# A change to a kernel

A Trainium2 kernel in Tile. Each change is traced through the code before it is run; then its result is given, and at the end why.

## The inputs

The reference program's inputs, by name, type and shape:

~~~text
x: float32 [6250, 64]
src: int32 [200000]
dst: int32 [200000]
edge_attr_64: float32 [200000, 64]
edge_weight1: float32 [200000, 1]
L0_gnn_Wa: float32 [64, 64]
L0_gnn_att_w: float32 [128, 1]
L0_gnn_Wg: float32 [64, 64]
L0_gnn_gate_w: float32 [192, 1]
L1_gnn_eng: float32 [64]
L1_gnn_enb: float32 [64]
L1_gnn_eW1: float32 [64, 256]
L1_gnn_eb1: float32 [256]
L1_gnn_eW2: float32 [256, 64]
L1_gnn_eb2: float32 [64]
L1_gnn_Wq: float32 [3, 64, 64]
L1_gnn_bq: float32 [3, 64]
L1_gnn_Wkn: float32 [3, 64, 64]
L1_gnn_bkn: float32 [3, 64]
L1_gnn_Wke: float32 [3, 64, 64]
L1_gnn_bke: float32 [3, 64]
L1_gnn_Wvn: float32 [3, 64, 64]
L1_gnn_bvn: float32 [3, 64]
L1_gnn_Wve: float32 [3, 64, 64]
L1_gnn_bve: float32 [3, 64]
L1_gnn_Wself: float32 [3, 64, 64]
L1_gnn_bself: float32 [3, 64]
L1_gnn_Wih: float32 [3, 64, 64]
L1_gnn_bih: float32 [3, 64]
L1_gnn_Whh: float32 [3, 64, 64]
L1_gnn_bhh: float32 [3, 64]
L1_gnn_Wout: float32 [3, 64, 64]
L1_gnn_bout: float32 [3, 64]
L1_gnn_n1g: float32 [3, 64]
L1_gnn_n1b: float32 [3, 64]
L1_gnn_n2g: float32 [3, 64]
L1_gnn_n2b: float32 [3, 64]
L1_gnn_mW1: float32 [3, 64, 256]
L1_gnn_mb1: float32 [3, 256]
L1_gnn_mW2: float32 [3, 256, 64]
L1_gnn_mb2: float32 [3, 64]
L1_gnn_ng: float32 [64]
L1_gnn_nb: float32 [64]
~~~

## The kernel

This version passes the check below. Parts that the changes do not touch are left out, as marked.

~~~python
from contextlib import ExitStack
import concourse.bass as bass
import concourse.tile as tile
from concourse import bass_isa, mybir
from concourse.bass import ds
from concourse.masks import make_identity
from concourse._compat import with_exitstack
F32 = mybir.dt.float32
BF = mybir.dt.bfloat16
I32 = mybir.dt.int32
AF = mybir.ActivationFunctionType
ALU = mybir.AluOpType
AX = mybir.AxisListType
P = 128
D = 64
H = 8
HD = D // H
N = 6250
NB = 49
NP = NB * P
E = 200000
EC = 1568
EP = P * EC
EL = E - (P - 1) * EC
TT = 32
IT = EP // (P * TT)
ITF = E // (P * TT)
PL = (E - ITF * P * TT) // TT
RC = 16
K = 8
GB = 7
W0 = 132
W1 = 128
CB = 4
NEG = -3.0e38
SLOPE = 0.01
EPS = 1e-5
CAPS = (50, 45, 43, 41, 40, 40, 39, 38, 38, 37, 37, 36, 36, 36, 35, 35, 35, 34, 34, 34, 33, 33, 33, 32, 32,
        32, 32, 31, 31, 31, 30, 30, 30, 29, 29, 29, 29, 28, 28, 27, 27, 27, 26, 26, 25, 25, 24, 23, 21)
LB = NB - 1
LN = N - LB * P
SPARE = P - LN
ORDER = (1, LB, 0) + tuple(range(2, LB))
CAPE = tuple(c + c % 2 for c in CAPS)
FIRST = tuple(sum(CAPS[:b]) for b in range(NB + 1))
SLOTS = FIRST[NB]
SUB = 4
SW = EC // SUB
R = 16
TOP = 512
V = 72
F0 = 131
FO = 66
CH = 24
GUESS = float(0x5F1FFFF9)
K1, K2 = 0.703952253, 2.38924456
KC = 1.0 / (0.5 * K1 * (1 + 3.2e-7)) ** 2
F16 = mybir.dt.float16
def bcast_rows(ap, n, parts):
    return bass.AP(tensor=ap.tensor, offset=ap.offset, ap=[[0, parts], [1, n]])
def cuts(c, last=False):
    if last:
        k = (c - 6) // 2 * 2
        return [(0, k), (k, c)]
    n = -(-c // CH)
    w = 2 * -(-c // (2 * n))
    return [(k, min(k + w, c)) for k in range(0, c, w)]
@with_exitstack
def gnn_resnorm(ctx: ExitStack, tc: tile.TileContext, ins: dict, out: bass.AP):
    nc = tc.nc
    PSUM = bass.MemoryType.PSUM
    const = ctx.enter_context(tc.tile_pool(name="fconst", bufs=1))
    keep = ctx.enter_context(tc.tile_pool(name="fkeep", bufs=1))
    dram = ctx.enter_context(tc.tile_pool(name="fdram", bufs=1, space=bass.MemoryType.DRAM))
    meta_d = dram.tile([EP, 2], I32, name="meta_d")
    t0_d = dram.tile([NP, F0], F32, name="ft0_d")
    own_d = dram.tile([NP, FO], F32, name="own_d")
    left_i = const.tile([P, SW], I32, name="left_i")
    nc.gpsimd.iota(left_i, pattern=[[-1, SW]], base=TOP, channel_multiplier=0)
    row_i = const.tile([P, 168], I32, name="frow_i")
    nc.gpsimd.iota(row_i, pattern=[[1, 168]], base=0, channel_multiplier=0)
    part_i = const.tile([P, P], I32, name="fpart_i")
    nc.gpsimd.iota(part_i, pattern=[[0, P]], base=0, channel_multiplier=1)
    ident = const.tile([P, P], F32, name="fident")
    make_identity(nc, ident)
    row_f = const.tile([P, P], F32, name="frow_f")
    nc.vector.tensor_copy(row_f, row_i[:, :P])
    norm_c = const.tile([P, 2, 2], F32, name="norm_c")
# ... lines 89 to 91 left out
    ones = const.tile([P, P], F32, name="fones")
    nc.vector.memset(ones, 1.0)
    st_i = keep.tile([P, NB], I32, name="st_i")
    id_i = keep.tile([P, NB], I32, name="id_i")
    off = keep.tile([P, NB], F32, name="off")
    end = keep.tile([P, NB], F32, name="end")
    has = keep.tile([P, NB], F32, name="fhas")
    hash_ = keep.tile([P, NB], F32, name="hash")
    rdeg = keep.tile([P, NB], F32, name="rdeg")
    flag = keep.tile([P, 1], I32, name="flag")
    with tc.tile_pool(name="hd", bufs=1) as hd, tc.tile_pool(name="hd2", bufs=2) as hd2, \
            tc.tile_pool(name="hd_ps", bufs=1, space=PSUM) as hps, tc.tile_pool(name="hd_ps2", bufs=3, space=PSUM) as hps2:
        di = hd.tile([P, EC], I32, name="fdi")
        dnx = hd.tile([P, 1], I32, name="dnx")
        nc.vector.memset(di[96:P, EL:], N)
        nc.vector.memset(dnx, N)
        def load(t, a):
            nc.sync.dma_start(t[0:96, :], a[: 96 * EC].rearrange("(p c) -> p c", c=EC))
            nc.sync.dma_start(t[96 : P - 1, :], a[96 * EC : (P - 1) * EC].rearrange("(p c) -> p c", c=EC))
            nc.sync.dma_start(t[P - 1 : P, :EL], a[(P - 1) * EC :].unsqueeze(0))
# ... lines 112 to 115 left out
        meta = hd.tile([P, EC, 2], I32, name="fmeta")
        with tc.tile_pool(name="fraw", bufs=1) as raw:
            sr = raw.tile([P, EC], I32, name="fsr")
            wr = raw.tile([P, EC], I32, name="fwr")
# ... lines 120 to 126 left out
        wcat = hd.tile([P, 132], F32, name="fwcat")
# ... lines 128 to 133 left out
        av = hd.tile([P, 2, D], F32, name="fav")
        nc.sync.dma_start(av.rearrange("p a d -> p (a d)"), bcast_rows(ins["L0_gnn_att_w"], 2 * D, P))
        xs = hd.tile([P, NB, D], F32, name="xs")
        own = hd.tile([P, NB, FO], F32, name="fown")
# ... lines 138 to 141 left out
        row_h = hd.tile([P, 168], F16, name="frow_h")
        nc.vector.tensor_copy(row_h, row_i)
        part_f = hd.tile([P, P], F32, name="fpart_f")
        nc.vector.tensor_copy(part_f, part_i)
        before = hd.tile([P, P], F32, name="fbefore")
        nc.vector.tensor_tensor(before, part_f, row_f, ALU.is_lt)
        befm_h = hd.tile([P, P], BF, name="befm_h")
        nc.vector.tensor_scalar(befm_h, before, -1.0, None, ALU.add)
        ones_h = hd.tile([P, P], BF, name="ones_h")
        nc.vector.memset(ones_h, 1.0)
        shift = hd.tile([NB, NB], F32, name="shift")
        nc.vector.scalar_tensor_tensor(shift, part_f[:NB, :NB], 1.0, row_f[:NB, :NB], op0=ALU.add, op1=ALU.is_equal)
        vrow = hd.tile([P, V], F16, name="vrow")
        nc.vector.tensor_scalar(vrow, row_f[:, :V], -1.0, float(V - 1), ALU.mult, ALU.add)
        real_i = hd.tile([P, NB], I32, name="real_i")
        nc.gpsimd.iota(real_i, pattern=[[P, NB]], base=0, channel_multiplier=1)
        real = hd.tile([P, NB], F32, name="real")
        nc.vector.tensor_scalar(real, real_i, float(N), None, ALU.is_lt)
        left = hd.tile([P, 1, SW], F32, name="left")
        nc.vector.tensor_copy(left[:, 0, :], left_i)
        nc.vector.memset(left[:, :, 0:1], 0.0)
        capt = hd.tile([P, NB], F32, name="capt")
        limt = hd.tile([P, NB], F32, name="limt")
# ... lines 165 to 175 left out
        spare = hd.tile([P, 2], F32, name="spare")
        nc.vector.tensor_scalar(spare[:, 0:1], part_f[:, 0:1], float(LN), None, ALU.is_ge)
        nc.vector.tensor_scalar(spare[:, 1:2], part_f[:, 0:1], float(LN), None, ALU.is_lt)
        lend = hd.tile([P, P], F32, name="lend")
        nc.vector.scalar_tensor_tensor(lend, part_f, float(LN), row_f, op0=ALU.add, op1=ALU.is_equal)
        step = hd.tile([P, SUB, SW], F32, name="step")
        sf = step.rearrange("p s c -> p (s c)")
        key = hd.tile([P, SUB, SW], F32, name="key")
# ... lines 184 to 186 left out
        nc.vector.scalar_tensor_tensor(key, step, 1.0, left.to_broadcast([P, SUB, SW]), op0=ALU.min, op1=ALU.mult)
        at = hd.tile([P, SUB, R + 1], F32, name="fat")
        nc.vector.memset(at[:, :, 0:1], float(TOP))
        lo_i = hd.tile([P, 2, SUB], I32, name="flo_i")
        nc.vector.tensor_single_scalar(lo_i[:, 0, :], d4[:, :, 0], P - 1, ALU.bitwise_and)
        nc.vector.tensor_single_scalar(lo_i[:, 1, :], d4[:, :, 0], 7, ALU.logical_shift_right)
        lo_h = hd.tile([P, 2, SUB], F16, name="flo_h")
        nc.vector.tensor_scalar(lo_h[:, 0, :], lo_i[:, 0, :], float(R), None, ALU.add)
        nc.vector.tensor_copy(lo_h[:, 1, :], lo_i[:, 1, :])
        ohl = hd.tile([P, SUB, P + 2 * R], F16, name="fohl")
        ohh = hd.tile([P, SUB, NB], F16, name="fohh")
# ... lines 198 to 201 left out
        cnt_h = hd.tile([P, SUB, R], F16, name="cnt_h")
        lw = hd.tile([P, SUB, R, NB], F16, name="flw")
        pd = hps.tile([NB, 512], F32, name="fpd")
# ... lines 205 to 215 left out
        degt = hd.tile([NB, 2 * P], F32, name="degt")
        nc.vector.memset(degt[:, P + R :], 0.0)
        nc.vector.tensor_copy(degt[:, : P + R], pd[:, : P + R])
        pn = hps.tile([P, 512], F32, name="fpn")
        nc.tensor.matmul(pn[:, :NB], degt[:, :P], ident[:NB, :NB], start=True, stop=False)
        nc.tensor.matmul(pn[:, :NB], degt[:, P:], shift, start=False, stop=True)
        deg = hd.tile([P, NB], F32, name="fdeg")
        nc.vector.tensor_tensor(deg, pn[:, :NB], real, ALU.mult)
        dm = hd.tile([P, NB], F16, name="fdm")
        nc.vector.tensor_scalar(dm, deg, float(V - 1), None, ALU.min)
        oh = hd.tile([P, NB, V], BF, name="foh")
        tsb = hd.tile([P, V, NB], F32, name="tsb")
        for c in range(7):
# ... lines 229 to 231 left out
            pt = hps2.tile([P, 512], F32, name="fpt")
            nc.tensor.matmul(pt[:, : 7 * V], ones_h, oh[:, bs, :].rearrange("p b v -> p (b v)"), start=True, stop=True)
            nc.scalar.copy(tsb[:, :, bs], pt[:, : 7 * V].rearrange("p (b v) -> p v b", b=7))
        ssb = hd.tile([P, V, NB], F32, name="ssb")
        tf = tsb.rearrange("p v b -> p (v b)")
        nc.vector.tensor_tensor_scan(ssb.rearrange("p v b -> p (v b)"), tf, tf, 0.0, ALU.add, ALU.max)
        rank = hd.tile([P, NB], F32, name="frank")
        for c in range(7):
            pt = hps2.tile([P, 512], F32, name="fpt")
# ... lines 241 to 244 left out
            sel = hd2.tile([P, 7, V], F32, name="fsel")
            nc.vector.tensor_tensor(sel, pv, oh[:, bs, :], ALU.mult)
            nc.vector.tensor_reduce(rank[:, bs], sel, AX.X, ALU.add)
        tot = hd.tile([NB, 1], F32, name="ftot")
        nc.tensor.matmul(pn[:NB, 128:129], deg, ones[:, 0:1], start=True, stop=True)
        nc.vector.tensor_copy(tot, pn[:NB, 128:129])
        totb = hd.tile([NB, P], F32, name="ftotb")
# ... lines 252 to 254 left out
        st_n = hd.tile([P, NB], I32, name="st_n")
        nc.vector.tensor_copy(st_n, pn[:, 192 : 192 + NB])
        vi = hd.tile([P, 2, NB], I32, name="fvi")
        nc.vector.tensor_single_scalar(vi[:, 0, :], st_n, 9, ALU.logical_shift_right)
        nc.vector.tensor_single_scalar(vi[:, 1, :], st_n, 511, ALU.bitwise_and)
        val = hd.tile([P, NB, 3], F16, name="fval")
        nc.vector.tensor_copy(val[:, :, 0:2], vi.rearrange("p k b -> p b k"))
        nc.vector.tensor_copy(val[:, :, 2], dm)
        rk_i = hd.tile([P, 3, NB], I32, name="rk_i")
        rk_h = hd.tile([P, 2, NB], F16, name="rk_h")
        pi = hps.tile([P, 512], F32, name="fpd")
        for c in range(7):
# ... lines 267 to 271 left out
            rl = hd2.tile([P, 7, P], F16, name="frl")
            nc.vector.tensor_tensor(rl, rk_h[:, 0, bs].unsqueeze(2).to_broadcast([P, 7, P]),
                                    row_h[:, :P].unsqueeze(1).to_broadcast([P, 7, P]), ALU.is_equal)
            rb = hd2.tile([P, 7, NB], F16, name="frb")
            nc.vector.tensor_tensor(rb, rk_h[:, 1, bs].unsqueeze(2).to_broadcast([P, 7, NB]),
                                    row_h[:, :NB].unsqueeze(1).to_broadcast([P, 7, NB]), ALU.is_equal)
            rv = hd2.tile([P, 7, 5, NB], F16, name="frv")
# ... lines 279 to 285 left out
        sv = hd.tile([P, 5, NB], F32, name="fsv")
        nc.vector.tensor_copy(sv.rearrange("p k b -> p (k b)"), pi[:, : 5 * NB])
        st_f = hd.tile([P, 2, NB], F32, name="st_f")
        dcap = hd.tile([P, NB], F32, name="dcap")
# ... lines 290 to 313 left out
        t0 = hd.tile([P, NB, F0], F32, name="ft0")
# ... lines 315 to 318 left out
        for b in range(0, NB, 6):
            nb = min(6, NB - b)
            px = hps.tile([P, 3 * P], F32, name="fpx")
# ... lines 322 to 326 left out
            xt = hd2.tile([P, 3 * P], F32, name="fxt")
            nc.scalar.copy(xt[:r, :w], px[:r, :w])
            for h in range(min(2, nb)):
                r = slice(h * D, (h + 1) * D)
                n = (nb + 1 - h) // 2
                pm = hps.tile([P, 3, 132], F32, name=f"fpm{h}")
# ... lines 333 to 342 left out
        bad = hd.tile([P, 2], F32, name="bad")
        nc.vector.scalar_tensor_tensor(key.rearrange("p s c -> p (s c)"), sf, -1.0, sf, op0=ALU.add, op1=ALU.mult,
                                       accum_out=bad[:, 0:1])
        vio = hd.tile([P, 4], F32, name="vio")
# ... lines 347 to 361 left out
def passes(ctx, tc, ins, out, meta_d, t0_d, own_d, ident, row_f, ones, norm_c, st_i, id_i, off, end, has, hash_, rdeg):
    nc = tc.nc
    PSUM = bass.MemoryType.PSUM
    st = ctx.enter_context(tc.tile_pool(name="st", bufs=1))
    lwp = ctx.enter_context(tc.tile_pool(name="flw", bufs=2))
    dram = ctx.enter_context(tc.tile_pool(name="pdram", bufs=1, space=bass.MemoryType.DRAM))
    tabs = [dram.tile([NP, W1], F32, name=f"tab{i}") for i in range(2)]
    ht_d = [[dram.tile([D + 1, P], F32, name=f"ht{i}_{b}_d") for b in range(NB)] for i in range(2)]
    x1_d = dram.tile([NP, D], F32, name="x1_d")
    ea_d = [dram.tile([P, CAPE[b] // 2 * P], F32, name=f"ea{b}_d") for b in range(NB)]
    x = st.tile([P, NB, D], F32, name="fx")
    q = st.tile([P, NB, D], F32, name="fq")
    idx = st.tile([P, SLOTS], I32, name="fidx")
    am = st.tile([P, SLOTS], F32, name="fam")
    hts = [st.tile([D + 1, P], F32, name=f"fht{i}") for i in range(3)]
# ... lines 377 to 379 left out
    ov0 = st.tile([P, 2 * D + 3], F32, name="ov0")
# ... lines 381 to 383 left out
    ov1 = st.tile([P, D + 2 * H], F32, name="ov1")
    nc.vector.memset(ov1, 0.0)
    nc.vector.memset(ov1[:, D : D + H], NEG)
    def weights(l):
        def g1(nm):
            return ins["L1_gnn_" + nm][l]
        w = {}
        w["wc"] = wc = lwp.tile([D + 1, 5 * D], F32, name="fwc")
        bx = lwp.tile([D + 1, 3 * D], F32, name="fbx")
# ... lines 393 to 401 left out
        w["wkv"] = lwp.tile([P, 2 * D], F32, name="fwkv")
# ... lines 403 to 405 left out
        w["wih"] = lwp.tile([D, D], F32, name="fwih")
        nc.sync.dma_start(w["wih"], g1("Wih"))
        w["wout"] = lwp.tile([D, D], F32, name="fwout")
        nc.sync.dma_start(w["wout"], g1("Wout"))
        w["m1"] = lwp.tile([D, 4 * D], F32, name="fm1")
        nc.sync.dma_start(w["m1"], g1("mW1"))
        w["m2"] = lwp.tile([P, 2, D], F32, name="fm2")
        nc.sync.dma_start(w["m2"], g1("mW2").rearrange("(s k) d -> k s d", k=P))
        w["mb1"] = lwp.tile([P, 2], F32, name="fmb1")
        with nc.allow_non_contiguous_dma(reason="a small bias"):
            nc.sync.dma_start(w["mb1"], g1("mb1").rearrange("(s k) -> k s", k=P))
        w["br"] = lwp.tile([1, 2, D], F32, name="fbr")
        nc.sync.dma_start(w["br"][:, 0, :], g1("bout").unsqueeze(0))
        nc.sync.dma_start(w["br"][:, 1, :], g1("mb2").unsqueeze(0))
        w["nrm"] = lwp.tile([D, 4], F32, name="fnrm")
# ... lines 421 to 423 left out
    def rsqrt(wk, v, n, name):
        y = wk.tile([P, n], F32, name=f"{name}_y")
        t = wk.tile([P, n], F32, name=f"{name}_t")
# ... lines 427 to 436 left out
    def norm(wk, dst, v):
        s6 = wk.tile([P, 6], F32, name="n_s6")
        mv = wk.tile([P, 2], F32, name="n_mv")
        vv = wk.tile([P, 2, 1], F32, name="n_vv")
        nc.vector.bn_stats(s6, v)
        nc.vector.bn_aggr(mv, s6)
        nc.vector.scalar_tensor_tensor(vv.rearrange("p k o -> p (k o)"), norm_c[:, 0], mv[:, 1:2], norm_c[:, 1],
                                       op0=ALU.mult, op1=ALU.add)
        r = rsqrt(wk, vv, 1, "n")
        nc.vector.tensor_scalar(dst, v, mv[:, 0:1], r, ALU.subtract, ALU.mult)
    def flip(wk, tps, v, name, scale=None, shift=None):
        pt = tps.tile([D, P], F32, name="f_tr" if scale is not None else "f_ta")
        nc.tensor.transpose(pt, v, ident)
        t = wk.tile([D, P], F32, name=name)
        if scale is None:
            nc.scalar.copy(t, pt)
        else:
            nc.scalar.activation(t, pt, AF.Identity, bias=shift, scale=scale)
        return t
    def prepare(wk, tps, mps, w, b, tab, hd):
        hn = wk.tile([P, D], F32, name="p_hn")
        norm(wk, hn, x[:, b, :])
        pt = tps.tile([D, P], F32, name="f_tr")
# ... lines 460 to 464 left out
        pm = mps.tile([P, 3 * D], F32, name="p_pm")
        nc.tensor.matmul(pm, ht, w["wc"][:, : 3 * D], start=True, stop=True)
        kv = wk.tile([P, 2 * D], F32, name="p_kv")
# ... lines 468 to 473 left out
    with tc.tile_pool(name="e1", bufs=1) as wp, tc.tile_pool(name="e_g", bufs=5) as gp, \
            tc.tile_pool(name="e_m", bufs=3) as mp, tc.tile_pool(name="e_x", bufs=2) as xp, \
            tc.tile_pool(name="e_w", bufs=2) as wk, tc.tile_pool(name="e_tr", bufs=2, space=PSUM) as tps, \
            tc.tile_pool(name="e_h", bufs=3, space=PSUM) as hps, tc.tile_pool(name="e_e", bufs=2, space=PSUM) as eps2, \
            tc.tile_pool(name="e_p", bufs=1, space=PSUM) as mps:
        w1 = wp.tile([P, 4 * D], F32, name="fw1")
        eg = wp.tile([P, 3], F32, name="feg")
# ... lines 481 to 485 left out
        w2 = wp.tile([P, 2, D], F32, name="fw2")
        nc.sync.dma_start(w2, ins["L1_gnn_eW2"].rearrange("(s k) d -> k s d", k=P))
        b1 = wp.tile([P, 2], F32, name="fb1")
        with nc.allow_non_contiguous_dma(reason="a small bias"):
            nc.sync.dma_start(b1, ins["L1_gnn_eb1"].rearrange("(s k) -> k s", k=P))
        g2 = wp.tile([P, D], F32, name="fg2")
        nc.sync.dma_start(g2, bcast_rows(ins["L0_gnn_gate_w"][D : 2 * D], D, P))
        got = {}
        def meet(b):
            c, ce, f = CAPS[b], CAPE[b], FIRST[b]
            me = mp.tile([P, c, 2], I32, name="me")
            nc.gpsimd.indirect_dma_start(out=me.rearrange("p c k -> p (c k)"), out_offset=None, in_=meta_d[:],
                                         in_offset=bass.IndirectOffsetOnAxis(ap=st_i[:, b : b + 1], axis=0))
            ow = mp.tile([P, FO], F32, name="ow")
            nc.gpsimd.indirect_dma_start(out=ow[:], out_offset=None, in_=own_d[:],
                                         in_offset=bass.IndirectOffsetOnAxis(ap=id_i[:, b : b + 1], axis=0))
            xe = xp.tile([P, ce, D], F32, name="xe")
# ... lines 503 to 505 left out
            vm = mp.tile([P, c], F32, name="vm")
            sw = mp.tile([P, c], F32, name="sw")
            wg = mp.tile([P, c], F32, name="wg")
            si = mp.tile([P, c], I32, name="si")
            s0 = mp.tile([P, 2], F32, name="s0")
# ... lines 511 to 517 left out
            ivm = mp.tile([P, c], F32, name="ivm")
# ... lines 519 to 523 left out
        def fetch(b):
            m = got[b]
            m["g"] = []
            for k0, k1 in cuts(CAPS[b], b == ORDER[-1]):
                g = gp.tile([P, CH, F0], F32, name="g0")
                for k in range(k0, k1):
                    nc.gpsimd.indirect_dma_start(
                        out=g[:, k - k0, :], out_offset=None, in_=t0_d[:],
                        in_offset=bass.IndirectOffsetOnAxis(ap=m["si"][:, k : k + 1], axis=0))
                m["g"].append((k0, k1, g))
        def features(b):
            ce, xe = CAPE[b], got[b]["xe"]
            sm = wk.tile([P, 3, ce], F32, name="f_sm")
# ... lines 537 to 539 left out
            for k0, k1 in cuts(ce):
                sq = wk.tile([P, CH, D], F32, name="f_sq")
# ... lines 542 to 547 left out
            for k0 in range(0, ce, 8):
                n = (min(k0 + 8, ce) - k0) // 2
                w = n * P
                pt = tps.tile([P, 4 * P], F32, name="f_tr")
# ... lines 552 to 554 left out
                xt = wk.tile([P, 4 * P], F32, name="f_xt")
                nc.scalar.activation(xt[:, :w], pt[:, :w], AF.Identity, bias=eg[:, 1:2], scale=eg[:, 0:1])
                pe = eps2.tile([P, 4 * P], F32, name="f_pe")
                hid = [wk.tile([P, 2, 4 * P], F32, name=f"f_hid{h}") for h in range(2)]
                for s in range(2):
                    for h in range(2):
                        r = slice(h * D, (h + 1) * D)
                        ph = hps.tile([P, 4 * P], F32, name="f_ph")
# ... lines 563 to 568 left out
                ea = wk.tile([P, 4 * P], F32, name="ea")
                nc.vector.tensor_scalar(ea[:, :w], pe[:, :w], eg[:, 2:3], None, ALU.add)
                nc.sync.dma_start(ea_d[b][:, k0 // 2 * P : k0 // 2 * P + w], ea[:, :w])
        def absorb(b):
            c, f, m = CAPS[b], FIRST[b], got.pop(b)
            ow, vm, wg = m["ow"], m["vm"], m["wg"]
            sc = wk.tile([P, 2, c], F32, name="a_sc")
            part = wk.tile([P, 4, 2, D], F32, name="a_part")
# ... lines 577 to 589 left out
            acc = wk.tile([P, 2 * D + 3], F32, name="a_acc")
# ... lines 591 to 604 left out
            o4 = wk.tile([P, 5], F32, name="a_o4")
# ... lines 606 to 609 left out
            if b == 0:
                o = ov0[:, 2 * D :]
                f2 = wk.tile([P, 3], F32, name="a_f2")
# ... lines 613 to 621 left out
            gm = wk.tile([P, D], F32, name="a_gm")
# ... lines 623 to 630 left out
            xr = wk.tile([P, D], F32, name="a_xr")
# ... lines 632 to 643 left out
    with tc.tile_pool(name="l1", bufs=1) as fp, tc.tile_pool(name="l_g", bufs=5) as gp, \
            tc.tile_pool(name="l_e", bufs=4) as ep, tc.tile_pool(name="l_w", bufs=2) as wk, \
            tc.tile_pool(name="l_k", bufs=3, space=PSUM) as kps, tc.tile_pool(name="l_tr", bufs=1, space=PSUM) as tps, \
            tc.tile_pool(name="l_m", bufs=3, space=PSUM) as mps:
        gb = fp.tile([P, 2, D], F32, name="fgb")
        nc.sync.dma_start(gb[:, 0, :], bcast_rows(ins["L1_gnn_ng"], D, P))
        nc.sync.dma_start(gb[:, 1, :], bcast_rows(ins["L1_gnn_nb"], D, P))
        for l in range(3):
# ... lines 652 to 655 left out
            def fetch1(b):
                f, gs = FIRST[b], []
                hv = wk.tile([D + 1, P], F32, name="hv", bufs=3)
                nc.sync.dma_start(hv, hd[b][:])
                xv = None
                if l == 2:
                    xv = wk.tile([P, D], F32, name="xv", bufs=3)
                    nc.sync.dma_start(xv, x1_d[b * P : (b + 1) * P])
                for k0, k1 in cuts(CAPS[b], b == ORDER[-1]):
                    ke = k1 + k1 % 2
                    ea = ep.tile([P, CH // 2 * P], F32, name="eal")
                    nc.sync.dma_start(ea[:, : (ke - k0) // 2 * P], ea_d[b][:, k0 // 2 * P : ke // 2 * P])
                    g = gp.tile([P, CH, W1], F32, name="g1")
                    for k in range(k0, k1):
                        nc.gpsimd.indirect_dma_start(
                            out=g[:, k - k0, :], out_offset=None, in_=tab[:],
                            in_offset=bass.IndirectOffsetOnAxis(ap=idx[:, f + k : f + k + 1], axis=0))
                    gs.append((k0, k1, g, ea))
                got[b] = (gs, hv, xv)
            def attend(b):
                c, f = CAPS[b], FIRST[b]
                gs, hv, xv = got.pop(b)
                al = wk.tile([P, c, H], F32, name="b_al")
                for k0, k1, g, ea in gs:
                    for u in range(k0, k1, 8):
                        n = min(u + 8, k1) - u
                        for h in range(min(2, n)):
                            r = slice(h * D, (h + 1) * D)
                            pk = kps.tile([P, 4, W1], F32, name="b_pk")
                            m = (n + 1 - h) // 2
                            for j in range(m):
                                k = (u - k0) // 2 + j
                                nc.tensor.matmul(pk[:, j, :], ea[r, k * P : (k + 1) * P], w["wkv"][r],
                                                 start=True, stop=True)
                            gu = g[:, u - k0 + h : u - k0 + n : 2, :]
                            nc.vector.tensor_add(gu, gu, pk[:, :m])
                    nk = k1 - k0
                    t = wk.tile([P, CH, D], F32, name="b_t")
                    nc.vector.tensor_tensor(t[:, :nk], g[:, :nk, :D], q[:, b, :].unsqueeze(1).to_broadcast([P, nk, D]),
                                            ALU.mult)
                    nc.vector.tensor_reduce(al[:, k0:k1], t[:, :nk].rearrange("p k (h d) -> p k h d", h=H), AX.X, ALU.add)
                nc.vector.tensor_tensor(al, al, am[:, f : f + c].unsqueeze(2).to_broadcast([P, c, H]), ALU.add)
                md = wk.tile([P, 2, H], F32, name="b_md")
                nc.vector.tensor_reduce(md[:, 0], al.rearrange("p k h -> p h k"), AX.X, ALU.max)
                nc.vector.tensor_tensor(al, al, md[:, 0].unsqueeze(1).to_broadcast([P, c, H]), ALU.subtract)
                nc.scalar.activation(al, al, AF.Exp)
                nc.vector.tensor_reduce(md[:, 1], al.rearrange("p k h -> p h k"), AX.X, ALU.add)
                ag = wk.tile([P, 4, D], F32, name="b_ag")
                for i, (k0, k1, g, ea) in enumerate(gs):
                    nk = k1 - k0
                    v = g[:, :nk, D:]
                    vh = v.rearrange("p k (h d) -> p k h d", h=H)
                    nc.vector.tensor_tensor(vh, vh, al[:, k0:k1].unsqueeze(3).to_broadcast([P, nk, H, HD]), ALU.mult)
                    nc.vector.tensor_reduce(ag[:, i, :], v.rearrange("p k d -> p d k"), AX.X, ALU.add)
                for i in range(1, len(gs)):
                    nc.vector.tensor_add(ag[:, 0, :], ag[:, 0, :], ag[:, i, :])
# ... lines 712 to 716 left out
                if b == 0:
                    f2 = wk.tile([P, 3, H], F32, name="b_f2")
# ... lines 719 to 734 left out
                pg = mps.tile([D, 2, P], F32, name="p_pm")
# ... lines 736 to 738 left out
                gt = wk.tile([D, 3, P], F32, name="b_gt")
# ... lines 740 to 743 left out
                po = mps.tile([P, 3 * D], F32, name="p_pm")
# ... lines 745 to 749 left out
                h2 = wk.tile([P, D], F32, name="b_h2")
                norm(wk, h2, xb)
                h2t = flip(wk, tps, h2, "b_h2t", w["nrm"][:, 2:3], w["nrm"][:, 3:4])
                hid = wk.tile([P, 2, P], F32, name="b_hid")
                ph = []
                for s in range(2):
                    ph.append(mps.tile([P, P], F32, name="p_pm"))
# ... lines 757 to 759 left out
                po = mps.tile([P, 3 * D], F32, name="p_pm")
# ... lines 761 to 767 left out
                y = wk.tile([P, 2, D], F32, name="b_y")
# ... lines 769 to 783 left out
def general(ctx: ExitStack, tc: tile.TileContext, ins: dict, out: bass.AP):
    nc = tc.nc
    PSUM = bass.MemoryType.PSUM
    def bcast_rows(ap, n, parts):
        return bass.AP(tensor=ap.tensor, offset=ap.offset, ap=[[0, parts], [1, n]])
    const = ctx.enter_context(tc.tile_pool(name="const", bufs=1))
    state = ctx.enter_context(tc.tile_pool(name="state", bufs=1))
    dram = ctx.enter_context(tc.tile_pool(name="dram", bufs=1, space=bass.MemoryType.DRAM))
    meta_s = dram.tile([EP, 2], I32, name="meta_s")
    attr_s = dram.tile([EP, D], F32, name="attr_s")
    ea_d = dram.tile([IT * P, TT * D], F32, name="ea_d")
    t0_d = dram.tile([NP, W0], F32, name="t0_d")
    t1_d = dram.tile([NP, W1], F32, name="t1_d")
    s0_d = dram.tile([EP + K, W0], F32, name="s0_d")
    s1_d = dram.tile([EP + K, W1], F32, name="s1_d")
    ident = const.tile([P, P], F32, name="ident")
    make_identity(nc, ident)
    ident_h = const.tile([P, P], BF, name="ident_h")
    nc.vector.tensor_copy(ident_h, ident)
    row_i = const.tile([P, P], I32, name="row_i")
    nc.gpsimd.iota(row_i, pattern=[[1, P]], base=0, channel_multiplier=0)
    row_h = const.tile([P, P], BF, name="row_h")
    nc.vector.tensor_copy(row_h, row_i)
    row_f = const.tile([P, P], F32, name="row_f")
    nc.vector.tensor_copy(row_f, row_i)
    part_i = const.tile([P, P], I32, name="part_i")
    nc.gpsimd.iota(part_i, pattern=[[0, P]], base=0, channel_multiplier=1)
    part_f = const.tile([P, P], F32, name="part_f")
    nc.vector.tensor_copy(part_f, part_i)
    before = const.tile([P, P], F32, name="before")
    nc.vector.tensor_tensor(before, part_f, row_f, ALU.is_lt)
    before_h = const.tile([P, P], BF, name="before_h")
    nc.vector.tensor_copy(before_h, before)
    ones = const.tile([P, P], F32, name="ones")
    nc.vector.memset(ones, 1.0)
    eps = const.tile([P, 1], F32, name="eps")
    nc.vector.memset(eps, EPS)
    deg = state.tile([P, NB], F32, name="deg")
    has = state.tile([P, NB], F32, name="has")
    start = state.tile([P, NB], F32, name="start")
    x1 = state.tile([P, NB, D], F32, name="x1")
    steer = state.tile([P, 2], I32, name="steer")
# ... lines 826 to 828 left out
    def layernorm(v, pool, nb, sq_name, affine=None):
        st = pool.tile([P, 2, nb], F32, name=f"{sq_name}_st")
        sq = pool.tile([P, nb, D], F32, name=f"{sq_name}_sq")
# ... lines 832 to 843 left out
    def edge_setup(pool):
        di = pool.tile([P, EC], I32, name="di")
# ... lines 846 to 848 left out
        meta = pool.tile([P, EC, 2], I32, name="meta")
        with tc.tile_pool(name="raw", bufs=1) as raw:
            sr = raw.tile([P, EC], I32, name="sr")
            wr = raw.tile([P, EC], I32, name="wr")
            dn = raw.tile([P, EC], I32, name="dn")
# ... lines 854 to 856 left out
            def load(t, a, shift=0):
                n = a.shape[0]
                for p0, p1 in ((0, 112), (112, 127)):
                    nc.sync.dma_start(
                        t[p0:p1, :], a[p0 * EC + shift : p1 * EC + shift].rearrange("(p c) -> p c", c=EC))
                rest = n - (P - 1) * EC - shift
                nc.sync.dma_start(t[P - 1 : P, :rest], a[(P - 1) * EC + shift :].unsqueeze(0))
# ... lines 864 to 869 left out
            viol = raw.tile([P, EC], F32, name="viol")
            nc.vector.tensor_tensor(viol, di, dn, ALU.is_gt)
            vs = raw.tile([P, 1], F32, name="vs")
            nc.vector.tensor_reduce(vs, viol, AX.X, ALU.max)
            va = raw.tile([P, 1], F32, name="va")
            nc.gpsimd.partition_all_reduce(va, vs, P, bass_isa.ReduceOp.max)
            nc.vector.tensor_copy(steer[:, 0:1], va)
            lo = pool.tile([P, EC], BF, name="lo")
            hi = pool.tile([P, EC], BF, name="hi")
# ... lines 879 to 884 left out
    def one_hots(pool, lo16, hi16, n):
        ohl = pool.tile([P, n, P], BF, name="ohl")
        ohh = pool.tile([P, n, NB], BF, name="ohh")
        nc.vector.tensor_tensor(ohl, lo16.unsqueeze(2).to_broadcast([P, n, P]),
                                row_h.unsqueeze(1).to_broadcast([P, n, P]), ALU.is_equal)
        nc.vector.tensor_tensor(ohh, hi16.unsqueeze(2).to_broadcast([P, n, NB]),
                                row_h[:, :NB].unsqueeze(1).to_broadcast([P, n, NB]), ALU.is_equal)
        return ohl, ohh
    def degrees(lo, hi):
        with tc.tile_pool(name="hist", bufs=2) as hp, tc.tile_pool(name="hist_ps", bufs=1, space=PSUM) as hps:
            pd = hps.tile([P, 512], F32, name="pd")
# ... lines 896 to 901 left out
            pt = hps.tile([P, 512], F32, name="pt")
            nc.tensor.matmul(pt[:NB, 0:1], deg, ones[:, 0:1], start=True, stop=True)
            tot = hp.tile([NB, 1], F32, name="tot")
            nc.vector.tensor_copy(tot, pt[:NB, 0:1])
            totb = hp.tile([NB, P], F32, name="totb")
            nc.vector.tensor_copy(totb, tot.to_broadcast([NB, P]))
            ps = hps.tile([P, 512], F32, name="ps")
# ... lines 909 to 911 left out
            dm = hp.tile([P, 2], F32, name="dm")
            nc.vector.tensor_reduce(dm[:, 0:1], deg, AX.X, ALU.max)
            nc.gpsimd.partition_all_reduce(dm[:, 1:2], dm[:, 0:1], P, bass_isa.ReduceOp.max)
            di = hp.tile([P, 1], I32, name="dmi")
            nc.vector.tensor_scalar(di, dm[:, 1:2], float(K - 1), None, ALU.add)
            nc.vector.tensor_single_scalar(steer[:, 1:2], di, K.bit_length() - 1, ALU.logical_shift_right)
    def sort_edges(meta, lo, hi):
        a = ins["edge_attr_64"]
        with tc.tile_pool(name="sort", bufs=2) as sp, tc.tile_pool(name="sort1", bufs=1) as s1, \
                tc.tile_pool(name="sort_ps", bufs=2, space=PSUM) as sps, \
                tc.tile_pool(name="sort_ps1", bufs=1, space=PSUM) as sps1:
            cnt = s1.tile([P, RC + 1, NB], F32, name="cnt")
            nc.vector.tensor_copy(cnt[:, RC, :], start)
            def step(c, whole):
                lo16 = sp.tile([P, RC], BF, name="lo16")
                hi16 = sp.tile([P, RC], BF, name="hi16")
                me16 = sp.tile([P, RC, 2], I32, name="me16")
                at16 = sp.tile([P, RC, D], F32, name="at16")
# ... lines 930 to 943 left out
                lof = sp.tile([P, RC], F32, name="lof")
                nc.vector.tensor_copy(lof, lo16)
                nc.vector.tensor_copy(cnt[:, 0, :], cnt[:, RC, :])
                posf = sp.tile([P, RC], F32, name="posf")
                pos = sp.tile([P, RC], I32, name="pos")
                for u in range(0, RC, 8):
                    ph = sps1.tile([P, 8, D], F32, name="ph")
# ... lines 951 to 954 left out
                    pg = sps1.tile([P, 8, D], F32, name="pg")
                    for q in range(u, u + 8, 4):
                        pr = sps.tile([P, 4, P], F32, name="pr")
# ... lines 958 to 960 left out
                        oht = sp.tile([P, 4, P], F32, name="oht")
                        nc.vector.tensor_scalar(oht, pr, part_f[:, 0:1], None, ALU.is_equal)
                        eq = sp.tile([P, 4, P], BF, name="eq")
# ... lines 964 to 971 left out
                    sel = sp.tile([P, 8, NB], F32, name="sel")
# ... lines 973 to 984 left out
    def edge_mlp_weights(pool):
        w = {}
        w["w1"] = pool.tile([P, 4 * D], F32, name="ew1")
        w["g"] = pool.tile([P, 1], F32, name="eg")
        w["b"] = pool.tile([P, 1], F32, name="eb")
        w["b2"] = pool.tile([P, 1], F32, name="eb2")
# ... lines 991 to 996 left out
        w["w2"] = pool.tile([P, 2, D], F32, name="ew2")
        nc.sync.dma_start(w["w2"], ins["L1_gnn_eW2"].rearrange("(s k) d -> k s d", k=P))
        w["b1"] = pool.tile([P, 2], F32, name="eb1")
# ... lines 1000 to 1002 left out
    def edge_mlp_compute(w, pool, psum, xe, ea):
        layernorm(xe, pool, TT, "em")
        xv = xe.rearrange("p t d -> p (t d)")
        for q in range(TT // 8):
            pt = psum.tile([P, 4, P], F32, name="em_t")
            for j in range(4):
                nc.tensor.transpose(pt[:, j, :], xv[:, (4 * q + j) * P : (4 * q + j + 1) * P], ident)
            xt = pool.tile([P, 4 * P], F32, name="em_xt")
            nc.vector.tensor_scalar(xt, pt.rearrange("p a b -> p (a b)"), w["g"], w["b"], ALU.mult, ALU.add)
            pe = psum.tile([P, 4 * P], F32, name="em_e")
            for h in range(2):
                r = slice(h * D, (h + 1) * D)
                hid = pool.tile([P, 2, 4 * P], F32, name="em_hid")
                for s in range(2):
                    ph = psum.tile([P, 4 * P], F32, name="em_h")
# ... lines 1018 to 1022 left out
    def edge_mlp(w, rows, full):
        with tc.tile_pool(name="mlp_io", bufs=1) as io, tc.tile_pool(name="mlp", bufs=2) as wk, \
                tc.tile_pool(name="mlp_ps", bufs=2, space=PSUM) as ps:
            def load(pipe, it):
                xe = pipe.intermediate_tile([P, TT, D], F32, name="xe")
                nc.sync.dma_start(xe.rearrange("p t d -> p (t d)"), rows(it, P))
                return xe
            def compute(pipe, it, xe):
                ea = pipe.intermediate_tile([P, TT * D], F32, name="ea")
                edge_mlp_compute(w, wk, ps, xe, ea)
                return ea
            def store(pipe, it, ea):
                nc.sync.dma_start(ea_d[ds(it * P, P), :], ea)
            tc.For_i_pipelined([load, compute, store], 0, full, pool=io, unroll=2)
            if full < IT:
                xe = wk.tile([P, TT, D], F32, name="xl")
                ea = wk.tile([P, TT * D], F32, name="el")
# ... lines 1040 to 1043 left out
    def edge_pass(table, width, rows_out, extra, combine):
        mv = meta_s.rearrange("(i p t) k -> (i p) (t k)", p=P, t=TT)
        ov = rows_out[:EP].rearrange("(i p t) c -> (i p) (t c)", p=P, t=TT)
        with tc.tile_pool(name="ep_io", bufs=1) as io, tc.tile_pool(name="ep_ps", bufs=4, space=PSUM) as ps:
            def load(pipe, it):
                me = pipe.intermediate_tile([P, TT, 2], I32, name="me")
                nc.sync.dma_start(me.rearrange("p t k -> p (t k)"), mv[ds(it * P, P), :])
                return me
            def gather(pipe, it, me):
                g = pipe.intermediate_tile([P, TT, width], F32, name="g")
                for t in range(TT):
                    nc.gpsimd.indirect_dma_start(
                        out=g[:, t, :], out_offset=None, in_=table[:],
                        in_offset=bass.IndirectOffsetOnAxis(ap=me[:, t, 0:1], axis=0))
                wt = pipe.intermediate_tile([P, TT], F32, name="wt")
                nc.gpsimd.tensor_copy(wt, me.bitcast(F32)[:, :, 1])
                return (g, wt, *extra(pipe, it))
            def finish(pipe, it, got):
                g = got[0]
                combine(ps, *got)
                nc.sync.dma_start(ov[ds(it * P, P), :], g.rearrange("p t c -> p (t c)"))
            tc.For_i_pipelined([load, gather, finish], 0, IT, pool=io, unroll=2)
    def node_pass(rows_in, width, rounds, absorb):
        with tc.tile_pool(name="np_s", bufs=1) as s, tc.tile_pool(name="np_g", bufs=2) as gp, \
                tc.tile_pool(name="np_w", bufs=1) as wk:
            pos = s.tile([P, NB], F32, name="np_pos")
            rem = s.tile([P, NB], F32, name="np_rem")
            nc.vector.tensor_copy(pos, start)
            nc.vector.tensor_copy(rem, deg)
            with tc.For_i(0, rounds) as _:
                idx = s.tile([P, NB], I32, name="np_idx")
                nc.vector.tensor_scalar_min(idx, pos, float(EP))
                for b in range(0, NB, GB):
                    g = gp.tile([P, GB, K * width], F32, name="np_rows")
# ... lines 1078 to 1081 left out
                    no = gp.tile([P, GB, K], F32, name="np_no")
# ... lines 1083 to 1087 left out
    def softmax_step(wk, al, m, den, heads):
        mn = wk.tile([P, GB, heads], F32, name="sm_mn")
        nc.vector.tensor_reduce(mn, al.rearrange("p b k h -> p b h k"), AX.X, ALU.max)
        nc.vector.tensor_tensor(mn, mn, m, ALU.max)
        corr = wk.tile([P, GB, heads], F32, name="sm_corr")
# ... lines 1093 to 1097 left out
        sm = wk.tile([P, GB, heads], F32, name="sm_sum")
# ... lines 1099 to 1102 left out
    def transpose_nodes(psum, pool, v, nb, name, scale=None, shift=None):
        pt = psum.tile([D, CB * P], F32, name="tr")
        for j in range(nb):
            nc.tensor.transpose(pt[:, j * P : (j + 1) * P], v[:, j, :], ident)
        t = pool.tile([D + 1, CB * P], F32, name=name)
        nc.gpsimd.memset(t[D : D + 1, :], 1.0)
        if scale is None:
            nc.vector.tensor_copy(t[:D, : nb * P], pt[:, : nb * P])
        else:
            nc.vector.tensor_scalar(t[:D, : nb * P], pt[:, : nb * P], scale, shift, ALU.mult, ALU.add)
        return t
    chunks = [(b, min(CB, NB - b)) for b in range(0, NB, CB)]
    loc0 = state.tile([P, NB, 2], F32, name="loc0")
    with tc.tile_pool(name="w0", bufs=1) as wp, tc.tile_pool(name="n0", bufs=2) as wk, \
            tc.tile_pool(name="n0_ps", bufs=2, space=PSUM) as ps:
        wcat = wp.tile([D, W0], F32, name="wcat")
# ... lines 1119 to 1122 left out
        for i, col in ((0, 128), (1, 130)):
            av = wp.tile([D, D], F32, name=f"av{i}")
# ... lines 1125 to 1127 left out
        for b, nb in chunks:
            xt = transpose_nodes(ps, wk, x1[:, b : b + nb, :], nb, "xt")
            t0 = wk.tile([P, CB, W0], F32, name="t0")
            for j in range(nb):
                pm = ps.tile([P, 512], F32, name="pm")
# ... lines 1133 to 1136 left out
        zr = wp.tile([K, W0], F32, name="zr")
# ... lines 1138 to 1140 left out
    with tc.tile_pool(name="edges", bufs=1) as ep:
# ... lines 1142 to 1148 left out
    def combine0(ps, g, wt):
        nc.vector.tensor_tensor(g[:, :, D:], g[:, :, D:], wt.unsqueeze(2).to_broadcast([P, TT, W0 - D]), ALU.mult)
    edge_pass(t0_d, W0, s0_d, lambda pipe, it: (), combine0)
    with tc.tile_pool(name="l0", bufs=1) as lp:
        m = lp.tile([P, NB, 1], F32, name="m0")
        den = lp.tile([P, NB, 1], F32, name="den0")
        acc = lp.tile([P, NB, D], F32, name="acc0")
        mx = lp.tile([P, NB, D], F32, name="mx0")
        mean = lp.tile([P, NB], F32, name="mean0")
# ... lines 1158 to 1162 left out
        def absorb0(wk, b, g, no):
            bs = slice(b, b + GB)
            nof = no.rearrange("p b k -> p (b k)")
            e = wk.tile([P, GB, K, 1], F32, name="e0")
# ... lines 1167 to 1173 left out
            t = wk.tile([P, GB * K, D], F32, name="t0w")
            r = wk.tile([P, GB, D], F32, name="r0w")
# ... lines 1176 to 1180 left out
            yes = wk.tile([P, GB * K], F32, name="yes0")
            nc.vector.tensor_scalar(yes, nof, -1.0, 1.0, ALU.mult, ALU.add)
            nc.vector.tensor_mul(yes, yes, g[:, :, 129])
            ms = wk.tile([P, GB], F32, name="ms0")
            nc.vector.tensor_reduce(ms, yes.rearrange("p (b k) -> p b k", k=K), AX.X, ALU.add)
            nc.vector.tensor_add(mean[:, bs], mean[:, bs], ms)
            t2 = wk.tile([P, GB * K, D], F32, name="t1w")
            r2 = wk.tile([P, GB, D], F32, name="r1w")
# ... lines 1189 to 1193 left out
        g2 = lp.tile([P, D], F32, name="g2")
        nc.sync.dma_start(g2, bcast_rows(ins["L0_gnn_gate_w"][D : 2 * D], D, P))
        gv = lp.tile([P, NB], F32, name="gv")
        tmp = lp.tile([P, NB], F32, name="tmp0")
# ... lines 1198 to 1214 left out
    x = state.tile([P, NB, D], F32, name="x")
    nc.vector.tensor_copy(x, x1)
    for l in range(3):
        def g1(nm):
            return ins["L1_gnn_" + nm][l]
        lw = tc.alloc_tile_pool(name=f"lw{l}", bufs=1)
        q = lw.tile([P, NB, D], F32, name="q")
        hs = lw.tile([P, NB, 2 * D], F32, name="hs")
        wc = lw.tile([D + 1, 5 * D], F32, name="wc")
# ... lines 1224 to 1226 left out
        bx = lw.tile([D + 1, 3 * D], F32, name="bx")
# ... lines 1228 to 1231 left out
        wkv = lw.tile([P, 2 * D], F32, name="wkv")
# ... lines 1233 to 1235 left out
        wih = lw.tile([D, D], F32, name="wih")
        nc.sync.dma_start(wih, g1("Wih"))
        wout = lw.tile([D + 1, D], F32, name="wout")
        nc.sync.dma_start(wout[:D], g1("Wout"))
        nc.sync.dma_start(wout[D : D + 1], g1("bout").unsqueeze(0))
        m1 = lw.tile([D, 4 * D], F32, name="m1")
        nc.sync.dma_start(m1, g1("mW1"))
        m2 = lw.tile([P, 2, D], F32, name="m2")
        nc.sync.dma_start(m2, g1("mW2").rearrange("(s k) d -> k s d", k=P))
        mb1 = lw.tile([P, 2], F32, name="mb1")
        with nc.allow_non_contiguous_dma(reason="a small bias"):
            nc.sync.dma_start(mb1, g1("mb1").rearrange("(s k) -> k s", k=P))
        mb2 = lw.tile([1, D], F32, name="mb2")
        nc.sync.dma_start(mb2, g1("mb2").unsqueeze(0))
        nrm = lw.tile([D, 4], F32, name="nrm")
        for i, nm in enumerate(("n1g", "n1b", "n2g", "n2b")):
            nc.sync.dma_start(nrm[:, i : i + 1], g1(nm).unsqueeze(1))
        with tc.tile_pool(name="na", bufs=2) as wk, tc.tile_pool(name="na1", bufs=1) as w1p, \
                tc.tile_pool(name="na_ps", bufs=2, space=PSUM) as ps:
            hn = w1p.tile([P, NB, D], F32, name="hn")
            nc.vector.tensor_copy(hn, x)
            layernorm(hn, w1p, NB, "ln1")
            for b, nb in chunks:
                ht = transpose_nodes(ps, wk, hn[:, b : b + nb, :], nb, "ht", nrm[:, 0:1], nrm[:, 1:2])
                kv = wk.tile([P, CB, W1], F32, name="kv")
                for j in range(nb):
                    pm = ps.tile([P, 512], F32, name="pm")
# ... lines 1263 to 1267 left out
        def extra(pipe, it):
            ea = pipe.intermediate_tile([P, TT * D], F32, name="ea1")
            nc.sync.dma_start(ea, ea_d[ds(it * P, P), :])
            return (ea,)
        def combine1(ps, g, wt, ea):
            gh = g.rearrange("p (j h) c -> p h j c", h=2)
            for u in range(0, TT // 2, 4):
                for h in range(2):
                    r = slice(h * D, (h + 1) * D)
                    pk = ps.tile([P, 4, W1], F32, name="pk")
                    for j in range(4):
                        nc.tensor.matmul(pk[:, j, :], ea[r, (u + j) * P : (u + j + 1) * P], wkv[r, :],
                                         start=True, stop=True)
                    nc.vector.tensor_add(gh[:, h, u : u + 4, :], gh[:, h, u : u + 4, :], pk)
        edge_pass(t1_d, W1, s1_d, extra, combine1)
        m = lw.tile([P, NB, H], F32, name="m1s")
        den = lw.tile([P, NB, H], F32, name="den1")
        acc = lw.tile([P, NB, D], F32, name="acc1")
# ... lines 1286 to 1288 left out
        def absorb1(wk, b, g, no):
            bs = slice(b, b + GB)
            t = wk.tile([P, GB * K, D], F32, name="t1w")
# ... lines 1292 to 1294 left out
            al = wk.tile([P, GB, K, H], F32, name="al1")
# ... lines 1296 to 1300 left out
            t2 = wk.tile([P, GB * K, D], F32, name="t2w")
            r = wk.tile([P, GB, D], F32, name="r1w")
# ... lines 1303 to 1315 left out
        with tc.tile_pool(name="nu", bufs=2) as wk, tc.tile_pool(name="nu_ps", bufs=2, space=PSUM) as ps:
            for b, nb in chunks:
                bs = slice(b, b + nb)
                at = transpose_nodes(ps, wk, acc[:, bs, :], nb, "at")
                pg = ps.tile([P, CB, D], F32, name="pg")
                for j in range(nb):
                    nc.tensor.matmul(pg[:, j, :], at[:D, j * P : (j + 1) * P], wih, start=True, stop=True)
                gt = wk.tile([P, CB, D], F32, name="gt")
                up = wk.tile([P, CB, D], F32, name="up")
# ... lines 1325 to 1330 left out
                po = ps.tile([P, CB, D], F32, name="pg")
# ... lines 1332 to 1334 left out
                h2 = wk.tile([P, CB, D], F32, name="h2")
# ... lines 1336 to 1338 left out
                hid = wk.tile([P, 2, CB * P], F32, name="hid")
                for s in range(2):
                    ph = ps.tile([P, CB * P], F32, name="ph")
# ... lines 1342 to 1344 left out
                po = ps.tile([P, CB, D], F32, name="pg")
# ... lines 1346 to 1352 left out
    with tc.tile_pool(name="fin", bufs=1) as fp:
        gb = fp.tile([P, 2, D], F32, name="gb")
# ... lines 1355 to 1361 left out
_INS = ['x', 'src', 'dst', 'edge_attr_64', 'edge_weight1', 'L0_gnn_Wa', 'L0_gnn_att_w', 'L0_gnn_Wg', 'L0_gnn_gate_w'] + [
# ... lines 1363 to 1366 left out
_OUTS = [((N, D), 'float32')]
def kernel(**inputs):
# ... lines 1369 to 1375 left out
    for name in _INS:
        a = _np.ascontiguousarray(inputs[name])
        arrays[f"in_{name}_dram"] = a
        args[name] = nc.dram_tensor(f"in_{name}_dram", a.shape, _mybir.dt.from_np(a.dtype), kind="ExternalInput").ap()
    outs = []
    for i, (shape, dtype) in enumerate(_OUTS):
        dt = _mybir.dt.from_np(_np.dtype(dtype))
        outs.append(nc.dram_tensor(f"out_{i}_dram", shape, dt, kind="ExternalOutput").ap())
# ... lines 1384 to 1389 left out
~~~

## The check

Each version is built for the chip and then run in the instruction-level simulator with its race detector on. The run must end, and the outputs must be finite and agree with the reference within bounds. A version can fail by a data race, a semaphore race, a deadlock, NaN or inf, wrong values, a read of memory that it has not written, or a refusal by the build. The simulator fills memory that was never written with NaN and refuses most reads of bytes that still belong to an earlier tile. Tile gives a tile its slot at its first write; tiles of one tag take their slots in the order in which the code first writes them, while other ready work may be reordered; a deadlock over slots is found when the kernel is built.

## Change 1, to the kernel above

~~~diff
--- before.py
+++ after.py
@@ -644,7 +644,7 @@
     with tc.tile_pool(name="l1", bufs=1) as fp, tc.tile_pool(name="l_g", bufs=5) as gp, \
             tc.tile_pool(name="l_e", bufs=4) as ep, tc.tile_pool(name="l_w", bufs=2) as wk, \
             tc.tile_pool(name="l_k", bufs=3, space=PSUM) as kps, tc.tile_pool(name="l_tr", bufs=1, space=PSUM) as tps, \
-            tc.tile_pool(name="l_m", bufs=3, space=PSUM) as mps:
+            tc.tile_pool(name="l_m", bufs=2, space=PSUM) as mps, tc.tile_pool(name="l_a", bufs=1, space=PSUM) as aps:
         gb = fp.tile([P, 2, D], F32, name="fgb")
         nc.sync.dma_start(gb[:, 0, :], bcast_rows(ins["L1_gnn_ng"], D, P))
         nc.sync.dma_start(gb[:, 1, :], bcast_rows(ins["L1_gnn_nb"], D, P))
@@ -677,6 +677,8 @@
                 gs, hv, xv = got.pop(b)
                 al = wk.tile([P, c, H], F32, name="b_al")
                 for k0, k1, g, ea in gs:
+                    nk = k1 - k0
+                    t = wk.tile([P, CH, D], F32, name="b_t")
                     for u in range(k0, k1, 8):
                         n = min(u + 8, k1) - u
                         for h in range(min(2, n)):
@@ -687,25 +689,25 @@
                                 k = (u - k0) // 2 + j
                                 nc.tensor.matmul(pk[:, j, :], ea[r, k * P : (k + 1) * P], w["wkv"][r],
                                                  start=True, stop=True)
-                            gu = g[:, u - k0 + h : u - k0 + n : 2, :]
-                            nc.vector.tensor_add(gu, gu, pk[:, :m])
-                    nk = k1 - k0
-                    t = wk.tile([P, CH, D], F32, name="b_t")
-                    nc.vector.tensor_tensor(t[:, :nk], g[:, :nk, :D], q[:, b, :].unsqueeze(1).to_broadcast([P, nk, D]),
-                                            ALU.mult)
+                            us = slice(u - k0 + h, u - k0 + n, 2)
+                            nc.vector.tensor_add(pk[:, :m], g[:, us, :], pk[:, :m])
+                            nc.scalar.copy(g[:, us, D:], pk[:, :m, D:])
+                            nc.vector.tensor_tensor(t[:, us], pk[:, :m, :D],
+                                                    q[:, b, :].unsqueeze(1).to_broadcast([P, m, D]), ALU.mult)
                     nc.vector.tensor_reduce(al[:, k0:k1], t[:, :nk].rearrange("p k (h d) -> p k h d", h=H), AX.X, ALU.add)
                 nc.vector.tensor_tensor(al, al, am[:, f : f + c].unsqueeze(2).to_broadcast([P, c, H]), ALU.add)
                 md = wk.tile([P, 2, H], F32, name="b_md")
                 nc.vector.tensor_reduce(md[:, 0], al.rearrange("p k h -> p h k"), AX.X, ALU.max)
                 nc.vector.tensor_tensor(al, al, md[:, 0].unsqueeze(1).to_broadcast([P, c, H]), ALU.subtract)
-                nc.scalar.activation(al, al, AF.Exp)
-                nc.vector.tensor_reduce(md[:, 1], al.rearrange("p k h -> p h k"), AX.X, ALU.add)
+                ex = aps.tile([P, c, H], F32, name="b_ex")
+                nc.scalar.activation(ex, al, AF.Exp)
+                nc.vector.tensor_reduce(md[:, 1], ex.rearrange("p k h -> p h k"), AX.X, ALU.add)
                 ag = wk.tile([P, 4, D], F32, name="b_ag")
                 for i, (k0, k1, g, ea) in enumerate(gs):
                     nk = k1 - k0
                     v = g[:, :nk, D:]
                     vh = v.rearrange("p k (h d) -> p k h d", h=H)
-                    nc.vector.tensor_tensor(vh, vh, al[:, k0:k1].unsqueeze(3).to_broadcast([P, nk, H, HD]), ALU.mult)
+                    nc.vector.tensor_tensor(vh, vh, ex[:, k0:k1].unsqueeze(3).to_broadcast([P, nk, H, HD]), ALU.mult)
                     nc.vector.tensor_reduce(ag[:, i, :], v.rearrange("p k d -> p d k"), AX.X, ALU.add)
                 for i in range(1, len(gs)):
                     nc.vector.tensor_add(ag[:, 0, :], ag[:, 0, :], ag[:, i, :])
~~~

### Trace

1. The diff, hunk by hunk.
- Hunk 1: PSUM pool `l_m` (tag `p_pm`) goes from `bufs=3` to `bufs=2`; a new PSUM pool `l_a` with `bufs=1` is opened.
- Hunk 2: `nk` and `t = wk.tile([P, CH, D], ..., name="b_t")` move above the `u` loop.
- Hunk 3a: the add writes `pk[:, :m]` in PSUM in place of `g`; ScalarE copies `pk[:, :m, D:]` to `g[:, us, D:]`; VectorE writes `t[:, us]` from `pk[:, :m, :D]` and `q`.
- Hunk 3b: the exp goes to a new PSUM tile `ex` `[P, c, H]` (tag `b_ex`); the sum and the multiply of `vh` read `ex`.

2. PSUM banks. Each slot is padded to one 2 KiB bank.
- `b_pk` is 4·128·4 = 2048 B, three slots: 3 banks.
- `l_tr` holds tag `f_tr`, and `f_ta` if `flip` is called without a scale: 1 or 2 banks.
- `p_pm`: the shapes are `[D, 2, P]` 1024 B, `[P, 192]` 768 B and `[P, P]` 512 B, one bank per slot.
- Before: 3 + 2 + 3 = 8 at most. After: 3 + 2 + 2 + 1 = 8 at most.
- `b_ex` for c = 50 is 50·8·4 = 1600 B, below 2048 B.
The total fits the 8 banks.

3. Two slots for `p_pm`. Can a third tile be needed while two are held by readers that wait for it? The order in `attend` is `pg`, `po`, `ph[0]`, `ph[1]`, `po` again, and then probably `pm` in `prepare`. Slots alternate: `pg` A, `po` B, `ph[0]` A, `ph[1]` B, second `po` A, `pm` B.
- `ph[0]` needs `pg` released. `gt` is allocated straight after `pg`, and `ph` follows `norm(wk, h2, xb)`, which is later in the chain.
- `ph[1]` needs the first `po` released; `ph[0]` is live, which makes two.
- The second `po` needs `ph[0]` released. `hid` `[P, 2, P]` is allocated before the `ph` list, and lines 757 to 759 lie between the list and `po`.
The readers of `pg`, `po` and `ph` (lines 736 to 749, 757 to 767) are left out. The printed lines show a list of exactly two `ph` tiles and no line that needs three at once. A deadlock here is possible but is not shown.

4. Indices of `us`. With `CH` = 24, `cuts(50)` gives n = 3, w = 2·⌈50/6⌉ = 18: (0,18), (18,36), (36,50).
- Chunk (0,18), u = 0: n = 8; h = 0 gives m = 4, `us` = 0,2,4,6; h = 1 gives m = 4, `us` = 1,3,5,7.
- u = 16: n = 2; m = 1 for both halves, `us` = 16 and 17.
- Chunk (36,50), u = 44: n = 6; m = 3, `us` = 8,10,12 and 9,11,13. `nk` = 14, all rows covered.
- Odd case b = 1, c = 45: n = 2, w = 24, chunks (0,24), (24,45). At u = 40, n = 5: h = 0 has m = 3, `slice(16, 21, 2)` = 16,18,20; h = 1 has m = 2, `slice(17, 21, 2)` = 17,19. `nk` = 21, covered.
- Last block, `ORDER[-1]` = 47, c = 23: k = 17//2·2 = 16, chunks (0,16), (16,23). At u = 16, n = 7: m = 4 (0,2,4,6) and m = 3 (1,3,5).
- n = 1 occurs for c = 33 (w = 18, chunk (18,33), u = 26 gives n = 7; u = 34 is out of range), so not there; for c = 25, w = 14, chunk (14,25) ends with n = 3. If n = 1 arises, `range(min(2, n))` gives h = 0, m = 1, one row.
Every row of `t[:, :nk]` is written before `tensor_reduce(al[:, k0:k1], t[:, :nk]...)` reads it.

5. Values. The matmuls write `pk[:, j, :]` for j < m, and all three new instructions touch only `pk[:, :m]`, so no unwritten PSUM is read. Each matmul has `start=True`; the Trainium skill, "PSUM — Partial Sum Buffer", states that this clears bits, not data, so earlier columns j survive. After the add `pk` holds g + ea·wkv, the value the old code kept in `g`. The K half times `q` gives the old `t`; the V half returns to `g[:, us, D:]`, which `v = g[:, :nk, D:]` reads. `g[:, :, :D]` now stays raw, and no printed line reads it afterwards. On slot reuse, the next `start=True` matmul overwrites what VectorE left, whatever the bits were.

6. Legality of operands. The same page says a VectorE instruction may take at most one tensor input from PSUM and that VectorE and ScalarE writes to PSUM must be 4-byte types.
- The add has `g` in SBUF, `pk` in PSUM, fp32 output: legal. The in-place overlap is exact, element for element.
- `t` from `pk` and `q`: one PSUM input.
- `vh` times `ex`: one PSUM input, broadcast over `HD`.
- The reduce over `ex` reads fp32 from PSUM; the activation writes fp32.
No GpSimd instruction or DMA names `pk` or `ex`.

7. Bank conflict on `pk`. After the add, ScalarE reads columns `D:` and VectorE reads columns `:D` of one bank, all four quadrants. The same page warns that two engines on one bank and quadrant collide even when both only read disjoint columns. Is anything ordering them? Both accesses are to the same tile in Tile code outside any critical section, and Tile serializes any same-bank pair of two engines within one tensor. So `nc.vector.tensor_tensor(t[:, us], ...)` waits for `nc.scalar.copy`, which waits for the add, which waits for the matmuls: a chain with no cycle. The slot is released after all three accessors, so the matmul three tiles later waits for them.

8. Neighbours. On VectorE the multiply reads what the add wrote, a tracked dependency. The copy overwrites `g[:, us, D:]` after the add read it, and depends on the add through `pk`. On ScalarE the copies precede the exp, which depends on them only through the chain of step 7. The removed lines carried no manual waits.

9. `ex` with one slot. It is written whole by `nc.scalar.activation(ex, al, AF.Exp)`, then read only by VectorE. The next block's exp waits for the last `vh` multiply, which needs only the copies and `ex` of its own block. `al` no longer holds the exponentials; whether lines 712 to 734 read `al` is left out, and the printed lines carry the maximum and sum in `md`.

10. `b_t` has two slots; each chunk's `t` is released by its own reduce before the third chunk writes.

11. Weighing. No fault is certain. Possible ones, in order met: a slot deadlock on `p_pm` at build, resting on unseen lines; a bank conflict on `pk`; a hidden read of `al`. The riskiest new access is `nc.scalar.copy(g[:, us, D:], pk[:, :m, D:])` beside the VectorE read of `pk`, closed because both name the one tile `pk = kps.tile([P, 4, W1], ...)`. The version is expected to pass.

Verdict before the run: it passes the check (chance of passing: 77 in 100).

### Result

The version passed the check. It also gave the right result on a Trainium2 chip.

## Why change 1 passed

A near version failed with a data race:

~~~text
PsumBankConflict: PSUM bank conflict (core 0): PE WRITE(b_pk_18804) and the earlier PE WRITE(b_pk_18804) both use PSUM bank 0, partitions 0-31, and nothing orders them: the earlier instruction is PE instruction #3020 and engine PE is only synchronized with PE instructions through #3018. PSUM collision: two Tensor Engine matmuls from different row tiles (stationary operands at SBUF partitions 0 and 64, tiling mode 64x128) write the same PSUM bank quadrant (partitions 0-127 and 0-127) without ordering. The PE array runs different row tiles of one tiling mode concurrently; on trn2 this is NRT error 1004 (PSUM_COLLISION) at 4 or more fp32 columns per matmul and silently wrong sums at 1-2 columns [cut]
~~~

From that version to this one:

~~~diff
--- before.py
+++ after.py
@@ -680,17 +680,19 @@
                     nk = k1 - k0
                     t = wk.tile([P, CH, D], F32, name="b_t")
-                    for u in range(k0, k1, 4):
-                        n = min(u + 4, k1) - u
-                        pk = kps.tile([P, 4, W1], F32, name="b_pk")
-                        for j in range(n):
-                            k = u - k0 + j
-                            r = slice(k % 2 * D, (k % 2 + 1) * D)
-                            nc.tensor.matmul(pk[:, j, :], ea[r, k // 2 * P : (k // 2 + 1) * P], w["wkv"][r],
-                                             start=True, stop=True)
-                        us = slice(u - k0, u - k0 + n)
-                        nc.vector.tensor_add(pk[:, :n], g[:, us, :], pk[:, :n])
-                        nc.scalar.copy(g[:, us, D:], pk[:, :n, D:])
-                        nc.vector.tensor_tensor(t[:, us], pk[:, :n, :D], q[:, b, :].unsqueeze(1).to_broadcast([P, n, D]),
-                                                ALU.mult)
+                    for u in range(k0, k1, 8):
+                        n = min(u + 8, k1) - u
+                        for h in range(min(2, n)):
+                            r = slice(h * D, (h + 1) * D)
+                            pk = kps.tile([P, 4, W1], F32, name="b_pk")
+                            m = (n + 1 - h) // 2
+                            for j in range(m):
+                                k = (u - k0) // 2 + j
+                                nc.tensor.matmul(pk[:, j, :], ea[r, k * P : (k + 1) * P], w["wkv"][r],
+                                                 start=True, stop=True)
+                            us = slice(u - k0 + h, u - k0 + n, 2)
+                            nc.vector.tensor_add(pk[:, :m], g[:, us, :], pk[:, :m])
+                            nc.scalar.copy(g[:, us, D:], pk[:, :m, D:])
+                            nc.vector.tensor_tensor(t[:, us], pk[:, :m, :D],
+                                                    q[:, b, :].unsqueeze(1).to_broadcast([P, m, D]), ALU.mult)
                     nc.vector.tensor_reduce(al[:, k0:k1], t[:, :nk].rearrange("p k (h d) -> p k h d", h=H), AX.X, ALU.add)
                 nc.vector.tensor_tensor(al, al, am[:, f : f + c].unsqueeze(2).to_broadcast([P, c, H]), ALU.add)
~~~

The change holds because every `b_pk` tile is written from one row tile only. `pk = kps.tile([P, 4, W1], F32, name="b_pk")` stands inside `for h in range(min(2, n))`, so all matmuls into one `pk` use the same `r = slice(h * D, (h + 1) * D)`. The two halves get separate tiles of 4·128·4 = 2048 B, one bank each. The kernel before the change had the same arrangement.

The near version took one `pk` for four consecutive edges, with `r = slice(k % 2 * D, (k % 2 + 1) * D)`. Neighbouring matmuls then read `ea` from partitions 0 and 64 and wrote one bank. The message names this: two PE writes to `b_pk_18804`, bank 0, stationary operands at partitions 0 and 64, unordered. The rule comes from the message and from the Trainium skill, "PSUM — Partial Sum Buffer": different row tiles of one tiling mode must not write one bank and quadrant at once, and queue order does not separate them. The two agree, including error 1004 from four fp32 columns; these matmuls write 128.

The new ScalarE copy and VectorE multiply on `pk` name one tile, and Tile orders two engines on one bank of a tile. On slot reuse the next matmul waits for the tile's release. The race detector reported neither.

The trace in hindsight. Step 4 opens one sentence with "n = 1 occurs for c = 33" and takes it back in the same sentence. The case does arise for c = 35: chunk (18, 35) at u = 34 has n = 1, and its one row is covered as the step says. Step 7 decided it for the new accesses: copy and multiply name one `pk`, so they are serialized; steps 4 and 5 closed coverage and values. The trace did not examine matmuls from different row tiles on one bank, the fault of the near version, although step 11 quotes the allocation that prevents it. Step 3 rested on left-out readers of `pg`, `po` and `ph`, and step 9 on left-out lines that might read `al`. The result settles both: two `p_pm` slots build without deadlock, and the values agree. Step 2 left open whether `f_ta` is used, but its count of at most 8 banks holds either way.

To carry over. When a change reworks a loop whose matmuls take the stationary operand from different partition halves, check that each half writes its own PSUM tile or that a wait or an explicit drain stands between them, since queue order on TensorE does not separate row tiles of one tiling mode within one bank and quadrant.
